# Moving a second depthwise-convolution tap from the Vector engine to GpSimd, with a new scratch tile and re-counted tap semaphores

A Trainium2 kernel in raw Bass, reviewed for correctness before it was run.

## The reference

~~~python
import numpy as np
import jax
import jax.numpy as jnp
def _softmax(x, axis=-1):
    return jax.nn.softmax(x, axis=axis)
def _gelu(x):
    return jax.nn.gelu(x, approximate=True)
def _silu(x):
    return jax.nn.silu(x)
def _sigmoid(x):
    return jax.nn.sigmoid(x)
def _layernorm(x, axis=-1, eps=1e-05):
    m = jnp.mean(x, axis=axis, keepdims=True)
    v = jnp.var(x, axis=axis, keepdims=True)
    return (x - m) / jnp.sqrt(v + eps)
def _scatter_add(tgt, idx, src, axis=0):
    return tgt.at[idx].add(src)
def _segment_sum(src, seg, n):
    return jax.ops.segment_sum(src, seg, n)
kernel_name = 'mk_conv_seq_d1_conv_nchw384_r4_c4e9e3'
def setup_inputs(seed: int=0):
    np.random.seed(seed)
    _w = jnp.asarray
    def _rec_inputs():
        import jax
        import jax.numpy as jnp
        _gk = jax.random.key(seed)
        x = -0.0001476 + 0.9999 * jax.random.normal(jax.random.fold_in(_gk, 1), (32, 96, 56, 56), jnp.float32)
        return x
    x = _rec_inputs()
    def _L0_conv_setup():
        import jax, jax.numpy as jnp
        from jax import lax
        import numpy as np
        DIM = 96
        HEADS = 12
        WS = 7
        HEAD_DIM = DIM // HEADS
        SCALE = HEAD_DIM ** (-0.5)
        HIDDEN = 4 * DIM
        EPS = 1e-05
        _c = np.arange(WS)
        _cf = np.stack(np.meshgrid(_c, _c, indexing='ij'), axis=-1).reshape(-1, 2)
        _rel = _cf[:, None, :] - _cf[None, :, :] + (WS - 1)
        REL_IDX = jnp.asarray(_rel[..., 0] * (2 * WS - 1) + _rel[..., 1])
        def _layernorm(x, g, b):
            mu = x.mean(-1, keepdims=True)
            var = jnp.mean((x - mu) ** 2, axis=-1, keepdims=True)
            return (x - mu) * lax.rsqrt(var + EPS) * g + b
        def _attention(xw, ln_g, ln_b, qkv_w, qkv_b, proj_w, proj_b, bias_table):
            Bw, N, C = xw.shape
            xn = _layernorm(xw, ln_g, ln_b)
            qkv = (xn @ qkv_w.T + qkv_b).reshape(Bw, N, 3, HEADS, HEAD_DIM)
            qkv = qkv.transpose(2, 0, 3, 1, 4)
            q, k, v = (qkv[0], qkv[1], qkv[2])
            attn = jnp.einsum('bhnd,bhmd->bhnm', q * SCALE, k)
            bias = bias_table[REL_IDX]
            attn = attn + bias.transpose(2, 0, 1)[None]
            attn = jax.nn.softmax(attn, axis=-1)
            out = jnp.einsum('bhnm,bhmd->bhnd', attn, v)
            out = out.transpose(0, 2, 1, 3).reshape(Bw, N, C)
            return out @ proj_w.T + proj_b
        key = jax.random.key(seed)
        ks = jax.random.split(key, 8)
        s = 0.02
        return {'x': jax.random.normal(ks[0], (32, DIM, 56, 56), dtype=jnp.float32), 'ln_g': jnp.ones((DIM,), jnp.float32), 'ln_b': jnp.zeros((DIM,), jnp.float32), 'qkv_w': jax.random.normal(ks[1], (3 * DIM, DIM), jnp.float32) * s, 'qkv_b': jnp.zeros((3 * DIM,), jnp.float32), 'proj_w': jax.random.normal(ks[2], (DIM, DIM), jnp.float32) * s, 'proj_b': jnp.zeros((DIM,), jnp.float32), 'bias_table': jax.random.normal(ks[3], ((2 * WS - 1) ** 2, HEADS), jnp.float32) * s, 'conv_w': jax.random.normal(ks[4], (DIM, 1, 3, 3), jnp.float32) * 0.1, 'bn_g': jnp.ones((DIM,), jnp.float32), 'bn_b': jnp.zeros((DIM,), jnp.float32), 'bn_mean': jnp.zeros((DIM,), jnp.float32), 'bn_var': jnp.ones((DIM,), jnp.float32), 'w1': jax.random.normal(ks[5], (HIDDEN, DIM), jnp.float32) * s, 'b1': jnp.zeros((HIDDEN,), jnp.float32), 'w2': jax.random.normal(ks[6], (DIM, HIDDEN), jnp.float32) * s, 'b2': jnp.zeros((DIM,), jnp.float32), 'H': 56, 'W': 56}
    _L0_conv_all = _L0_conv_setup()
    _L0_conv_in = {k: v for k, v in _L0_conv_all.items() if k in ('ln_g', 'ln_b', 'qkv_w', 'qkv_b', 'proj_w', 'proj_b', 'bias_table', 'conv_w', 'bn_g', 'bn_b', 'bn_mean', 'bn_var', 'w1', 'b1', 'w2', 'b2')}
    del _L0_conv_all
    return {'x': x, 'L0_conv_ln_g': _L0_conv_in['ln_g'], 'L0_conv_ln_b': _L0_conv_in['ln_b'], 'L0_conv_qkv_w': _L0_conv_in['qkv_w'], 'L0_conv_qkv_b': _L0_conv_in['qkv_b'], 'L0_conv_proj_w': _L0_conv_in['proj_w'], 'L0_conv_proj_b': _L0_conv_in['proj_b'], 'L0_conv_bias_table': _L0_conv_in['bias_table'], 'L0_conv_conv_w': _L0_conv_in['conv_w'], 'L0_conv_bn_g': _L0_conv_in['bn_g'], 'L0_conv_bn_b': _L0_conv_in['bn_b'], 'L0_conv_bn_mean': _L0_conv_in['bn_mean'], 'L0_conv_bn_var': _L0_conv_in['bn_var'], 'L0_conv_w1': _L0_conv_in['w1'], 'L0_conv_b1': _L0_conv_in['b1'], 'L0_conv_w2': _L0_conv_in['w2'], 'L0_conv_b2': _L0_conv_in['b2']}
def reference(x, L0_conv_ln_g, L0_conv_ln_b, L0_conv_qkv_w, L0_conv_qkv_b, L0_conv_proj_w, L0_conv_proj_b, L0_conv_bias_table, L0_conv_conv_w, L0_conv_bn_g, L0_conv_bn_b, L0_conv_bn_mean, L0_conv_bn_var, L0_conv_w1, L0_conv_b1, L0_conv_w2, L0_conv_b2):
    import jax
    import jax.numpy as jnp
    def _L0_conv_ref(x, ln_g, ln_b, qkv_w, qkv_b, proj_w, proj_b, bias_table, conv_w, bn_g, bn_b, bn_mean, bn_var, w1, b1, w2, b2, H, W):
        import jax, jax.numpy as jnp
        from jax import lax
        import numpy as np
        DIM = 96
        HEADS = 12
        WS = 7
        HEAD_DIM = DIM // HEADS
        SCALE = HEAD_DIM ** (-0.5)
        HIDDEN = 4 * DIM
        EPS = 1e-05
        _c = np.arange(WS)
        _cf = np.stack(np.meshgrid(_c, _c, indexing='ij'), axis=-1).reshape(-1, 2)
        _rel = _cf[:, None, :] - _cf[None, :, :] + (WS - 1)
        REL_IDX = jnp.asarray(_rel[..., 0] * (2 * WS - 1) + _rel[..., 1])
        def _layernorm(x, g, b):
            mu = x.mean(-1, keepdims=True)
            var = jnp.mean((x - mu) ** 2, axis=-1, keepdims=True)
            return (x - mu) * lax.rsqrt(var + EPS) * g + b
        def _attention(xw, ln_g, ln_b, qkv_w, qkv_b, proj_w, proj_b, bias_table):
            Bw, N, C = xw.shape
            xn = _layernorm(xw, ln_g, ln_b)
            qkv = (xn @ qkv_w.T + qkv_b).reshape(Bw, N, 3, HEADS, HEAD_DIM)
            qkv = qkv.transpose(2, 0, 3, 1, 4)
            q, k, v = (qkv[0], qkv[1], qkv[2])
            attn = jnp.einsum('bhnd,bhmd->bhnm', q * SCALE, k)
            bias = bias_table[REL_IDX]
            attn = attn + bias.transpose(2, 0, 1)[None]
            attn = jax.nn.softmax(attn, axis=-1)
            out = jnp.einsum('bhnm,bhmd->bhnd', attn, v)
            out = out.transpose(0, 2, 1, 3).reshape(Bw, N, C)
            return out @ proj_w.T + proj_b
        B, C, H_in, W_in = x.shape
        seq = x.reshape(B, C, H * W).transpose(0, 2, 1)
        shortcut = seq
        if H <= WS and W <= WS:
            out = _attention(seq, ln_g, ln_b, qkv_w, qkv_b, proj_w, proj_b, bias_table)
        else:
            pad_b = -H % WS
            pad_r = -W % WS
            x_pad = x if pad_b == 0 and pad_r == 0 else jnp.pad(x, ((0, 0), (0, 0), (0, pad_b), (0, pad_r)))
            H_pad, W_pad = (H + pad_b, W + pad_r)
            nH, nW = (H_pad // WS, W_pad // WS)
            xw = x_pad.reshape(B, C, nH, WS, nW, WS)
            xw = xw.transpose(0, 2, 4, 3, 5, 1).reshape(B * nH * nW, WS * WS, C)
            ow = _attention(xw, ln_g, ln_b, qkv_w, qkv_b, proj_w, proj_b, bias_table)
            ow = ow.reshape(B, nH, nW, WS, WS, C).transpose(0, 5, 1, 3, 2, 4)
            out_full = ow.reshape(B, C, H_pad, W_pad)
            if pad_b > 0 or pad_r > 0:
                out_full = out_full[:, :, :H, :W]
            out = out_full.reshape(B, C, H * W).transpose(0, 2, 1)
        seq = shortcut + out
        x_local = seq.transpose(0, 2, 1).reshape(B, C, H, W)
        conv = lax.conv_general_dilated(x_local, conv_w, (1, 1), ((1, 1), (1, 1)), dimension_numbers=('NCHW', 'OIHW', 'NCHW'), feature_group_count=DIM)
        scale = (bn_g * lax.rsqrt(bn_var + EPS))[None, :, None, None]
        bn = (conv - bn_mean[None, :, None, None]) * scale + bn_b[None, :, None, None]
        seq2 = bn.reshape(B, C, H * W).transpose(0, 2, 1)
        h = jax.nn.gelu(seq2 @ w1.T + b1, approximate=False)
        seq = seq2 + (h @ w2.T + b2)
        return seq.transpose(0, 2, 1).reshape(B, C, H, W)
    def _gn(v, G=32, eps=1e-05):
        B_, C_, H_, W_ = v.shape
        g = v.reshape(B_, G, C_ // G, H_, W_)
        m = jnp.mean(g, axis=(2, 3, 4), keepdims=True)
        s = jnp.var(g, axis=(2, 3, 4), keepdims=True)
        return ((g - m) / jnp.sqrt(s + eps)).reshape(v.shape)
    def _ln_c(v, eps=1e-06):
        m = jnp.mean(v, axis=1, keepdims=True)
        s = jnp.var(v, axis=1, keepdims=True)
        return (v - m) / jnp.sqrt(s + eps)
    def _ln_t(v, eps=1e-05):
        m = jnp.mean(v, axis=-1, keepdims=True)
        s = jnp.var(v, axis=-1, keepdims=True)
        return (v - m) / jnp.sqrt(s + eps)
    def _to_tokens(v):
        B_, C_, H_, W_ = v.shape
        return v.reshape(B_, C_, H_ * W_).transpose(0, 2, 1)
    def _from_tokens(t, like):
        B_, C_, H_, W_ = like.shape
        return t.transpose(0, 2, 1).reshape(B_, C_, H_, W_)
    x = _L0_conv_ref(x, L0_conv_ln_g, L0_conv_ln_b, L0_conv_qkv_w, L0_conv_qkv_b, L0_conv_proj_w, L0_conv_proj_b, L0_conv_bias_table, L0_conv_conv_w, L0_conv_bn_g, L0_conv_bn_b, L0_conv_bn_mean, L0_conv_bn_var, L0_conv_w1, L0_conv_b1, L0_conv_w2, L0_conv_b2, 56, 56)
    return x
_drawn_inputs = setup_inputs
def setup_inputs(seed=0):
    import zlib
    import numpy as np
    out = dict(_drawn_inputs(seed))
    spreads = {'L0_conv_ln_g': (1.0, 0.6),
     'L0_conv_ln_b': (0.0, 0.8),
     'L0_conv_qkv_b': (0.0, 0.542),
     'L0_conv_proj_b': (0.0, 0.1),
     'L0_conv_bn_g': (1.0, 0.2),
     'L0_conv_bn_b': (0.0, 0.1),
     'L0_conv_bn_mean': (0.0, 0.1),
     'L0_conv_bn_var': (1.0, 0.2),
     'L0_conv_b1': (0.0, 0.1),
     'L0_conv_b2': (0.0, 0.1)}
    factors = {'L0_conv_qkv_w': 8.0, 'L0_conv_proj_w': 2.861, 'L0_conv_bias_table': 8.0}
    for name, (base, spread) in spreads.items():
        noise = np.random.default_rng([zlib.crc32(name.encode()), seed]).standard_normal(out[name].shape)
        drawn = base * np.exp(spread * noise) if base else spread * noise
        out[name] = jnp.asarray(drawn.astype(out[name].dtype))
    for name, factor in factors.items():
        out[name] = (out[name] * factor).astype(out[name].dtype)
    return out
~~~

## The kernel before

This version passed the check below.

~~~python
from contextlib import ExitStack
import numpy as np
import concourse.bass as bass
from concourse import mybir
F32, F16 = mybir.dt.float32, mybir.dt.float16
ALU, ACT, AX = mybir.AluOpType, mybir.ActivationFunctionType, mybir.AxisListType
BATCH, C, SIDE, WS, HEADS = 32, 96, 56, 7, 12
HD = C // HEADS
SCALE = HD ** -0.5
HID = 4 * C
NB = HID // 128
EPS = 1e-5
TOK = WS * WS
NW = SIDE // WS
NP = NW // 2
CT = NW * TOK
CPI = SIDE // WS
CHUNKS = BATCH * CPI
WP = 64
ROWS = 128
MAXROW = ROWS - 1
TERMS = 4 * HD
HIGH = ((2 * TERMS, 0, TOK),)
LOW = ((TERMS, 0, 32), (2 * TERMS + TOK, 32, 14), (3, 46, 1), (7, 47, 1), (11, 48, 1))
NG = HEADS // 4
HT = NP * TOK
PAD = SIDE + 2
CROW = WS * PAD
STEPS = CHUNKS + 8
IMAGE = C * SIDE * SIDE
UP = 256.0
LOADS = 32
UN = CPI
def block_program(nc, x, w_qkv, b_qkv_row, b_v, w_proj, w_proj_rows, b_proj, ln_g, ln_b, bias_q,
                  conv_w, bn_g, bn_b, bn_mean, bn_var, w1, b1, w2, b2, eye, low, half, out):
    ctx = ExitStack()
    with ctx:
        def sb(name, shape, dt=F32):
            return ctx.enter_context(nc.sbuf_tensor(name, shape, dt))
        def sem(name):
            return ctx.enter_context(nc.semaphore(name))
        def sems(name, n):
            return [sem(f"{name}{i}") for i in range(n)]
        wq_h, wq_l = sb("wq_h", [97, 3 * C], F16), sb("wq_l", [97, 3 * C], F16)
        wp = sb("wp", [C, C])
        cols = sb("cols", [C, 24])
        b1_c = sb("b1_c", [128, NB])
        w1_s, w2_s = sb("w1_s", [C, HID]), sb("w2_s", [128, NB, C])
        eye_f, eye_h = sb("eye_f", [128, 128]), sb("eye_h", [128, 128], F16)
        center, avg = sb("center", [C, C]), sb("avg", [C, C])
        hot_f, hot_h = sb("hot_f", [ROWS, WP]), sb("hot_h", [ROWS, WP], F16)
        low_c = sb("low_c", [ROWS, 1])
        half_c = sb("half_c", [128, 2])
        g_c, b_c, bv_c, bng_c, bnb_c, bnm_c, bnv_c, b2_c = (cols[:, i:i + 1] for i in range(8))
        sc_c, cb_c, bvs_c, eps_c = (cols[:, i:i + 1] for i in range(8, 12))
        cw_c = cols[:, 12:21]
        pb_c = cols[:, 21:22]
        x_sb = sb("x_sb", [C, CPI * CT])
        sq = sb("sq", [C, CT])
        rstd = sq
        xn = sb("xn", [C, NW, TOK])
        xh, xl = sb("xh", [97, 2, NW, WP], F16), sb("xl", [97, 2, NW, WP], F16)
        qh, ql, kh, kl = (sb(n, [C, 2, NW * WP], F16) for n in ("qh", "ql", "kh", "kl"))
        k_all = sb("k_all", [ROWS, 4, HEADS, NW * WP], F16)
        q_all = sb("q_all", [ROWS, 4, HEADS, NW * WP], F16)
        v32 = sb("v32", [128, 2, HEADS, NP, 4 * HD])
        mx, mxt = sb("mx", [128, 2, HEADS, NP], F16), sb("mxt", [HEADS * NP, 2, 128], F16)
        p32 = sb("p32", [128, NP, HEADS, TOK])
        o_sb = sb("o_sb", [128, 2, NG, HT])
        ox = sb("ox", [C, 2, 4, HT])
        inv = sb("inv", [C, 2, HT])
        ximg = sb("ximg", [C, PAD * PAD + 4])
        s2 = sb("s2", [97, 2, CT])
        g = sb("g", [128, NB, CT])
        y = sb("y", [97, 2, CT])
        bias_f = p32[:, 0, :, :]
        bias_h, bias_p = (o_sb[:, i, :, :].rearrange("p g t -> p (g t)").bitcast(F16)[:, 0:HEADS * TOK].rearrange("p (h t) -> p h t", t=TOK) for i in range(2))
        rows_f, wq_f = y[:, 0, 0:3 * C], y[:, 1, 0:3 * C]
        wq = g[0:97, 2, 0:3 * C]
        wpn_f = ox[:, 0, 0, 0:C]
        st_ps = ctx.enter_context(nc.psum_tensor("st_ps", [128, 2, 512], F32))
        sm_ps = ctx.enter_context(nc.psum_tensor("sm_ps", [128, 2, 512], F32))
        o_ps = ctx.enter_context(nc.psum_tensor("o_ps", [128, 512], F32))
        a_ps = ctx.enter_context(nc.psum_tensor("a_ps", [128, 512], F32))
        b_ps = ctx.enter_context(nc.psum_tensor("b_ps", [128, 512], F32))
        d_ps = ctx.enter_context(nc.psum_tensor("d_ps", [128, 512], F32))
        mxt_ps = sm_ps[0:HEADS * NP, 0, 0:64].bitcast(F16)
        HH = HEADS // 2
        HALF = HH * TOK
        loaded = sem("loaded")
        dve_setup, act_setup, pe_setup, pool_setup = sem("dve_setup"), sem("act_setup"), sem("pe_setup"), sem("pool_setup")
        ready, shift_done, blank = sem("ready"), sem("shift_done"), sem("blank")
        x_in = sems("x_in", 4)
        exp_in = sems("exp_in", 4)
        row_in = sems("row_in", 2)
        stored = sems("stored", 2)
        xc_done, sq_done, var_done, lnv_done, rstd_done, xn_done = (sem(n) for n in (
            "xc_done", "sq_done", "var_done", "lnv_done", "rstd_done", "xn_done"))
        xh_done, xl_done = sem("xh_done"), sem("xl_done")
        q_done, k_done, qh_done, kh_done, ql_done, kl_done = (sem(n) for n in (
            "q_done", "k_done", "qh_done", "kh_done", "ql_done", "kl_done"))
        v_done, v32_done = sem("v_done"), sem("v32_done")
        sm_done, max_done, mxt_done, mxt_out = sem("sm_done"), sem("max_done"), sem("mxt_done"), sem("mxt_out")
        st_done, p_done = sem("st_done"), sem("p_done")
        pv_done, o_done, ln_done, inv_done, norm_done = (sem(n) for n in ("pv_done", "o_done", "ln_done", "inv_done", "norm_done"))
        turn = sem("turn")
        o_in = sems("o_in", 2)
        proj_done, sum_done = sem("proj_done"), sem("sum_done")
        tap0_done, tap_done = sem("tap0_done"), sem("tap_done")
        hid_done, g_done = sem("hid_done"), sem("g_done")
        mlp_done, y_done = sem("mlp_done"), sem("y_done")
        def real(st, lag):
            u, e = st
            return not isinstance(u, int) or 0 <= UN * u + e - lag < CHUNKS
        def wait(eng, s, st, lag, per=1, k=None):
            u, e = st
            v = u * (UN * per) + ((e - lag) * per + (per if k is None else k))
            if not isinstance(v, int) or v > 0:
                eng.wait_ge(s, v)
        def wait_ring(eng, ring, st, lag, per=16):
            u, e = st
            n = len(ring)
            v = u * (UN // n * per) + ((e - lag) // n + 1) * per
            if not isinstance(v, int) or v > 0:
                eng.wait_ge(ring[(e - lag) % n], v)
        def place(st, lag):
            u, e = st
            return u + (e - lag) // UN, (e - lag) % UN
        def dram_place(st, lag):
            u, e = st
            img, r = (e - lag) // UN, (e - lag) % UN
            if isinstance(u, int):
                return (u + img) * IMAGE, 0, r * CT
            return nc.sync.snap((u - 1) * IMAGE), img + 1, r * CT
        def run(eng, step):
            for e in range(UN):
                step((0, e))
            with eng.Fori(1, CHUNKS // UN - 1) as u:
                for e in range(UN):
                    step((u, e))
            for s in range(CHUNKS - UN, STEPS):
                step((s // UN, s % UN))
        def dram_rows(t, at):
            base, img, col = at
            rows = t.rearrange("b c h w -> (b c h w)")[bass.ds(base, (img + 1) * IMAGE)].rearrange("(b c k) -> b c k", b=img + 1, c=C)
            return rows[img, :, col:col + CT]
        def words(ap):
            dims = " ".join("abcdefgh"[:len(ap.shape) - 1])
            flat = ap.rearrange(f"p {dims} -> p ({dims})")
            return flat if ap.dtype == F32 or ap.shape[-1] % 2 else flat.bitcast(F32)
        def by_windows(ap):
            return ap.rearrange("c (r w k) -> c w r k", w=NW, k=WS)
        def image_rows(st, lag, dy, dx):
            at = place(st, lag)[1] * CROW + dy * PAD + dx
            return ximg[:, at:at + CROW].rearrange("c (r q) -> c r q", q=PAD)[:, :, 0:SIDE]
        block = ctx.enter_context(nc.Block())
        @block.sync
        def _(sp):
            loads = [
                (wq_f[0:C, :], w_qkv), (rows_f[96:97, :], b_qkv_row), (pb_c, b_proj),
                (bv_c, b_v), (wpn_f, w_proj), (wp[:, :], w_proj_rows), (g_c, ln_g), (b_c, ln_b), (bng_c, bn_g), (bnb_c, bn_b),
                (bnm_c, bn_mean), (bnv_c, bn_var), (b2_c, b2), (cw_c, conv_w), (b1_c[:, :], b1), (w1_s[:, :], w1),
                (w2_s[:, :, :], w2), (eye_f[:, :], eye),
                (low_c[:, :], low), (half_c[:, :], half),
            ]
            for row, key, n in HIGH + LOW:
                loads.append((bias_f[row:row + n, :, :], bias_q[key:key + n]))
                loads.append((hot_f[row:row + n, :], eye[key:key + n, 0:WP]))
            sp.wait_ge(blank, 3)
            for dst, src in loads:
                sp.dma_start(dst, src).then_inc(loaded, 16)
            assert len(loads) == LOADS
            sp.wait_ge(loaded, 16 * LOADS)
            def load(c):
                sp.dma_start(x_sb[:, c * CT:(c + 1) * CT], dram_rows(x, (0, 0, c * CT))).then_inc(x_in[c % 4], 16)
            load(0)
            load(1)
            for r in stored:
                sp.sem_inc(r, 16)
            sp.wait_ge(ready, 4)
            def held(v):
                return v if isinstance(v, int) else nc.sync.snap(v)
            def count(st, lag, per=1):
                u, e = st
                return held(u * (UN * per) + (e - lag + 1) * per)
            def wait_for(s, v):
                if not isinstance(v, int) or v > 0:
                    sp.wait_ge(s, v)
            def term(t, n, st, part):
                c = st[1] - 1
                sp.dma_start(t[n:TERMS:4, c % 4, :, :], part[:, c % 2, :]).then_inc(exp_in[c % 4], 16)
            def step(st):
                e = st[1]
                c1, c3, c6, c8 = (count(st, lag) for lag in (1, 3, 6, 8))
                x_at, out_at = dram_place(st, -2), dram_place(st, 8)
                if real(st, 3):
                    wait_for(mxt_out, c3)
                    sp.dma_start(q_all[MAXROW:MAXROW + 1, (e - 3) % 4, :, :].rearrange("p h (n c) -> p (h n) c", c=2 * WP),
                                 mxt[:, (e - 3) % 2, :]).then_inc(row_in[(e - 3) % 2], 16)
                if real(st, -2):
                    wait_for(sum_done, c6)
                    sp.dma_start(x_sb[:, x_at[2]:x_at[2] + CT], dram_rows(x, x_at)).then_inc(x_in[(e + 2) % 4], 16)
                if real(st, 1):
                    wait_for(kh_done, c1)
                    term(k_all, 0, st, kh)
                    term(k_all, 2, st, kh)
                    wait_for(qh_done, c1)
                    term(q_all, 0, st, qh)
                    term(q_all, 1, st, qh)
                    wait_for(kl_done, c1)
                    term(k_all, 1, st, kl)
                if real(st, 8):
                    wait_for(y_done, c8)
                if real(st, 1):
                    wait_for(ql_done, c1)
                    term(q_all, 2, st, ql)
                if real(st, 8):
                    sp.dma_start(dram_rows(out, out_at), y[0:C, e % 2, :]).then_inc(stored[e % 2], 16)
            run(sp, step)
            for r in stored:
                sp.wait_ge(r, 16 * (CHUNKS // 2 + 1))
        @block.tensor
        def _(pe):
            mm = nc.tensor.matmul
            def three(o, sh, sl, mh, ml, start=True, stop=True):
                mm(o, sh, mh, start=start, stop=False)
                mm(o, sh, ml, start=False, stop=False)
                return mm(o, sl, mh, start=False, stop=stop)
            pe.wait_ge(loaded, 16 * LOADS)
            mm(a_ps[96:97, 0:3 * C], b_c, wq_f[0:C, :], start=True, stop=True)
            mm(b_ps[0:C, 0:1], wq_f[0:C, 2 * C:], b_c, start=True, stop=True).then_inc(pe_setup, 1)
            pe.wait_ge(shift_done, 1)
            mm(d_ps[0:C, 0:1], wpn_f, bvs_c, start=True, stop=True).then_inc(pe_setup, 1)
            pe.wait_ge(shift_done, 2)
            for k in range(NB):
                last = mm(st_ps[:, 0, k:k + 1], w1_s[:, k * 128:(k + 1) * 128], cb_c, start=True, stop=True)
            last.then_inc(pe_setup, 1)
            pe.wait_ge(ready, 4)
            def exp_scores(st, lag, q):
                if not real(st, lag):
                    return
                r = (st[1] - lag) % 4
                if q == 0:
                    wait_ring(pe, row_in, st, lag)
                wait(pe, p_done, st, lag, NP, q)
                for h in range(HEADS):
                    for w in range(2):
                        n, c0 = (2 * q + w) * WP, h % HH * TOK
                        last = mm(st_ps[64 * w:64 * w + TOK, h // HH, c0:c0 + TOK], k_all[:, r, h, n:n + TOK],
                                  q_all[:, r, h, n:n + TOK], start=True, stop=True)
                last.then_inc(st_done, 1)
            def max_scores(st, lag, p):
                if not real(st, lag):
                    return
                if p == 0:
                    wait_ring(pe, exp_in, st, lag, 6 * 16)
                    wait(pe, mxt_out, st, lag + 1)
                wait(pe, max_done, st, lag, NP, p)
                r = (st[1] - lag) % 4
                for h in range(HEADS):
                    for w in range(2):
                        n, c0 = (2 * p + w) * WP, h % HH * TOK
                        last = mm(sm_ps[64 * w:64 * w + TOK, h // HH, c0:c0 + TOK], q_all[0:MAXROW, r, h, n:n + TOK],
                                  k_all[0:MAXROW, r, h, n:n + TOK], start=True, stop=True)
                last.then_inc(sm_done, 1)
            def values_times_p(st, lag, q):
                if not real(st, lag):
                    return
                if q == 0:
                    wait(pe, v32_done, st, lag)
                wait(pe, p_done, st, lag, NP, q + 1)
                if q % 2 == 0:
                    wait(pe, o_done, st, lag, 2, q // 2)
                r = (st[1] - lag) % 2
                for g3 in range(NG):
                    for c4 in range(4):
                        h, at = 4 * g3 + c4, (2 * g3 + q % 2) * TOK
                        last = mm(o_ps[32 * c4:32 * c4 + 32, at:at + TOK], v32[:, r, h, q, :], p32[:, q, h, :], start=True, stop=True)
                last.then_inc(pv_done, 1)
            def centred(st):
                if not real(st, 0):
                    return
                wait_ring(pe, x_in, st, 0)
                wait(pe, ql_done, st, 1)
                r = place(st, 0)[1]
                mm(d_ps[0:C, 0:CT], center[:, :], x_sb[:, r * CT:(r + 1) * CT], start=True, stop=True).then_inc(xc_done, 1)
            def variance(st):
                if not real(st, 0):
                    return
                wait(pe, sq_done, st, 0)
                wait(pe, y_done, st, 8)
                mm(a_ps[0:C, 0:CT], avg[:, :], sq[:, :], start=True, stop=True).then_inc(var_done, 1)
            def queries(st):
                if not real(st, 1):
                    return
                wait(pe, xl_done, st, 1)
                if real(st, 8):
                    wait(pe, g_done, st, 8, NB, 2)
                r = (st[1] - 1) % 2
                three(d_ps[0:C, 0:CT], wq_h[:, 0:C], wq_l[:, 0:C], xh[:, r, :, 0:TOK], xl[:, r, :, 0:TOK]).then_inc(q_done, 1)
            def keys(st):
                if not real(st, 1):
                    return
                if real(st, 8):
                    wait(pe, g_done, st, 8, NB, 3)
                else:
                    wait(pe, kl_done, st, 2)
                    wait(pe, v32_done, st, 3)
                    wait(pe, sum_done, st, 6)
                r = (st[1] - 1) % 2
                three(b_ps[0:C, 0:CT], wq_h[:, C:2 * C], wq_l[:, C:2 * C], xh[:, r, :, 0:TOK], xl[:, r, :, 0:TOK]).then_inc(k_done, 1)
            def values(st):
                if not real(st, 2):
                    return
                if real(st, 1):
                    wait(pe, kl_done, st, 1)
                else:
                    wait(pe, g_done, st, 8, NB, 3)
                r = (st[1] - 2) % 2
                for n in range(NP):
                    s_h, s_l = (t[0:C, r, 2 * n:2 * n + 2, :].rearrange("c w n -> c (w n)") for t in (xh, xl))
                    last = three(b_ps[:, 0:NP * C].rearrange("p (h n d) -> p n h d", n=NP, d=HD)[:, n], s_h, s_l, wq_h[0:C, 2 * C:], wq_l[0:C, 2 * C:])
                last.then_inc(v_done, 1)
            def projection(st):
                if not real(st, 5):
                    return
                wait(pe, norm_done, st, 5)
                if real(st, 2):
                    wait(pe, v32_done, st, 2)
                else:
                    wait(pe, g_done, st, 8, NB, 3)
                for w in range(2):
                    o = b_ps[0:C, 0:CT].rearrange("c (r n w k) -> c w n r k", r=WS, w=2, k=WS)[:, w]
                    last = mm(o, wp[:, :], ox[:, (st[1] - 5) % 2, w, :].rearrange("c (n r k) -> c n r k", n=NP, k=WS), start=True, stop=True)
                last.then_inc(proj_done, 1)
            def hidden(st, lag, k):
                if not real(st, lag):
                    return
                if k == 0:
                    wait(pe, tap_done, st, lag, 8)
                    if real(st, 0):
                        wait(pe, lnv_done, st, 0)
                    else:
                        wait(pe, y_done, st, 8)
                elif k == 1:
                    if real(st, 0):
                        wait(pe, xn_done, st, 0)
                    elif real(st, 1):
                        wait(pe, ql_done, st, 1)
                    else:
                        wait(pe, g_done, st, 8, NB, 2)
                elif real(st, 6):
                    wait(pe, sum_done, st, 6)
                t = (a_ps, d_ps, b_ps)[k]
                mm(t[:, 0:CT], w1_s[:, k * 128:(k + 1) * 128], s2[0:C, (st[1] - lag) % 2, :], start=True, stop=True)\
                    .then_inc(hid_done, 1)
            def second(st, k):
                if not real(st, 8):
                    return
                wait(pe, g_done, st, 8, NB, k + 1)
                last = mm(a_ps[0:C, 0:CT], w2_s[:, k, :], g[:, k, :], start=k == 0, stop=k == NB - 1)
                if k == NB - 1:
                    last.then_inc(mlp_done, 1)
            def maxima_rows(st):
                if not real(st, 2):
                    return
                nc.tensor.transpose(mxt_ps, mx[:, st[1] % 2, :, :].rearrange("p h n -> p (h n)"), eye_h[:, :])\
                  .then_inc(mxt_done, 1)
            def step(st):
                hidden(st, 8, 2)
                max_scores(st, 2, 0)
                exp_scores(st, 4, 3)
                queries(st)
                keys(st)
                max_scores(st, 2, 1)
                second(st, 0)
                second(st, 1)
                values_times_p(st, 4, 2)
                values_times_p(st, 4, 3)
                max_scores(st, 2, 2)
                exp_scores(st, 3, 0)
                values(st)
                second(st, 2)
                centred(st)
                max_scores(st, 2, 3)
                exp_scores(st, 3, 1)
                variance(st)
                projection(st)
                exp_scores(st, 3, 2)
                values_times_p(st, 3, 0)
                if real(st, 2):
                    wait(pe, max_done, st, 2, NP)
                values_times_p(st, 3, 1)
                maxima_rows(st)
                hidden(st, 7, 0)
                hidden(st, 7, 1)
            run(pe, step)
        @block.scalar
        def _(act):
            af = nc.scalar.activation
            act.preload_act_table_set("natural_log_exp_and_others")
            act.wait_ge(loaded, 16 * LOADS)
            act.wait_ge(dve_setup, 1)
            af(sc_c, bnv_c, ACT.Ln, bias=eps_c).then_inc(act_setup, 1)
            act.wait_ge(act_setup, 1)
            af(sc_c, sc_c, ACT.Exp, scale=-0.5).then_inc(act_setup, 1)
            act.wait_ge(ready, 4)
            def exp(st, lag, q):
                if not real(st, lag):
                    return
                wait(act, st_done, st, lag, NP, q + 1)
                wait(act, pv_done, st, lag + 1, NP, q + 1)
                af(p32[:, q, :, :].rearrange("p (b h) n -> p b h n", b=2),
                   st_ps[:, :, 0:HALF].rearrange("p b (h n) -> p b h n", n=TOK), ACT.Exp).then_inc(p_done, 1)
            def inverses(st):
                if not real(st, 5):
                    return
                wait_ring(act, o_in, st, 5, 64)
                wait(act, norm_done, st, 6)
                af(inv[:, :, :], ox[:, (st[1] - 5) % 2, 2:4, :], ACT.Ln).then_inc(ln_done, 1)
                wait(act, ln_done, st, 5)
                af(inv[:, :, :], inv[:, :, :], ACT.Exp, scale=-1.0).then_inc(inv_done, 1)
            def outputs(st, lag, half):
                if not real(st, lag):
                    return
                wait(act, pv_done, st, lag, NP, 2 * half + 2)
                if half == 0:
                    wait_ring(act, o_in, st, lag + 2, 64)
                af(o_sb[:, (st[1] - lag) % 2, :, 2 * half * TOK:(2 * half + 2) * TOK],
                   o_ps[:, 0:2 * NG * TOK].rearrange("p (g n) -> p g n", g=NG), ACT.Identity).then_inc(o_done, 1)
            def high_part(st, ps, dst, done, out_):
                if not real(st, 1):
                    return
                wait_ring(act, exp_in, st, 3, 6 * 16)
                wait(act, done, st, 1)
                af(dst[:, (st[1] - 1) % 2, :].rearrange("c (w t) -> c w t", t=WP)[:, :, 0:TOK],
                   ps[0:C, 0:CT].rearrange("c (w t) -> c w t", t=TOK), ACT.Identity, scale=1 / UP).then_inc(out_, 1)
            def gelu(st, lag, k):
                if not real(st, lag):
                    return
                wait(act, hid_done, st, lag, NB, k + 1)
                af(g[:, k, :], (a_ps, d_ps, b_ps)[k][:, 0:CT], ACT.Gelu, bias=b1_c[:, k:k + 1]).then_inc(g_done, 1)
            def step(st):
                gelu(st, 8, 1)
                gelu(st, 8, 2)
                if real(st, 8):
                    act.preload_act_table_set("natural_log_exp_and_others")
                exp(st, 4, 3)
                inverses(st)
                high_part(st, b_ps, kh, k_done, kh_done)
                high_part(st, d_ps, qh, q_done, qh_done)
                outputs(st, 4, 1)
                exp(st, 3, 0)
                if real(st, 0):
                    wait(act, xc_done, st, 0)
                    wait(act, xn_done, st, 1)
                    af(sq[:, :], d_ps[0:C, 0:CT], ACT.Square).then_inc(sq_done, 1)
                exp(st, 3, 1)
                if real(st, 0):
                    wait(act, var_done, st, 0)
                    af(rstd[:, :], a_ps[0:C, 0:CT], ACT.Ln, bias=eps_c).then_inc(lnv_done, 1)
                    wait(act, lnv_done, st, 0)
                    af(rstd[:, :], rstd[:, :], ACT.Exp, scale=-0.5).then_inc(rstd_done, 1)
                if real(st, 0):
                    wait(act, xn_done, st, 0)
                    wait(act, v_done, st, 2)
                    af(xh[0:C, st[1] % 2, :, 0:TOK], xn[:, :, :], ACT.Identity).then_inc(xh_done, 1)
                exp(st, 3, 2)
                outputs(st, 3, 0)
                gelu(st, 7, 0)
            run(act, step)
        @block.gpsimd
        def _(pool):
            tt = nc.gpsimd.tensor_tensor
            for t in (q_all, xh, xl, qh, ql, kh, kl, v32):
                nc.gpsimd.memset(words(t[:]), 0.0)
            nc.gpsimd.memset(ximg[:, :], 0.0).then_inc(pool_setup, 1)
            pool.wait_ge(pool_setup, 1)
            nc.gpsimd.memset(xh[96:97, :, :, :], 1.0).then_inc(pool_setup, 1)
            pool.wait_ge(pool_setup, 2)
            pool.sem_inc(ready, 1)
            pool.wait_ge(ready, 4)
            def step(st):
                r = (st[1] - 1) % 2
                r4 = (st[1] - 4) % 2
                if real(st, 1):
                    wait(pool, xh_done, st, 1)
                    tt(xl[0:C, r, :, 0:TOK], xn[:, :, :], xh[0:C, r, :, 0:TOK], ALU.subtract).then_inc(xl_done, 1)
                if real(st, 6):
                    wait(pool, sum_done, st, 6)
                    wait(pool, y_done, st, 8)
                    tt(s2[0:C, st[1] % 2, :].rearrange("c (r q) -> c r q", q=SIDE), image_rows(st, 6, 0, 0),
                       cw_c[:, 0:1].unsqueeze(2).broadcast_to([C, WS, SIDE]), ALU.mult).then_inc(tap0_done, 1)
                if real(st, 4):
                    wait(pool, proj_done, st, 6)
                    wait(pool, o_done, st, 4, 2)
                    pool.sem_inc(turn, 1)
                    for x4 in range(4):
                        nc.gpsimd.dma_start(ox[:, r4, x4, :], o_sb[x4::4, r4, :, :]).then_inc(o_in[r4], 16)
            run(pool, step)
        @block.vector
        def _(dve):
            v = nc.vector
            at = [0]
            def link(ins):
                at[0] += 1
                ins.then_inc(dve_setup, 1)
                dve.wait_ge(dve_setup, at[0])
            link(v.memset(eps_c, EPS))
            v.memset(bias_f, 0.0).then_inc(blank, 1)
            v.memset(hot_f[:, :], 0.0).then_inc(blank, 1)
            dve.wait_ge(blank, 2)
            v.memset(hot_f[96:ROWS, 0:TOK], -1.0).then_inc(blank, 1)
            link(v.memset(avg[:, :], 1.0 / C))
            dve.wait_ge(loaded, 16 * LOADS)
            dve.wait_ge(pe_setup, 1)
            link(v.tensor_tensor(bvs_c, b_ps[0:C, 0:1], bv_c, ALU.add))
            dve.sem_inc(shift_done, 1)
            dve.wait_ge(act_setup, 2)
            link(v.tensor_tensor(sc_c, sc_c, bng_c, ALU.mult))
            link(v.tensor_tensor(cb_c, bnm_c, sc_c, ALU.mult))
            link(v.tensor_tensor(cb_c, bnb_c, cb_c, ALU.subtract))
            dve.sem_inc(shift_done, 1)
            v.tensor_scalar(cw_c, cw_c, sc_c, None, ALU.mult)
            v.tensor_tensor(b2_c, b2_c, cb_c, ALU.add)
            v.tensor_scalar(wq[0:C, :], wq_f[0:C, :], g_c, None, ALU.mult)
            v.tensor_copy(eye_h[:, :], eye_f[:, :])
            v.tensor_scalar(center[:, :], eye_f[0:C, 0:C], -1.0 / C, None, ALU.add)
            link(v.tensor_tensor(wq[96:97, :], a_ps[96:97, 0:3 * C], rows_f[96:97, :], ALU.add))
            link(v.tensor_scalar(wq[:, 0:C], wq[:, 0:C], SCALE, None, ALU.mult))
            dve.wait_ge(pe_setup, 2)
            v.tensor_tensor(pb_c, d_ps[0:C, 0:1], pb_c, ALU.add)
            dve.wait_ge(pe_setup, 3)
            link(v.tensor_tensor(b1_c[:, :], b1_c[:, :], st_ps[:, 0, 0:NB], ALU.add))
            for t in (st_ps, sm_ps):
                v.memset(t[:, :, 0:HALF], 0.0)
            link(v.tensor_scalar(wq_h[:, :], wq, UP, None, ALU.mult))
            v.scalar_tensor_tensor(wq_l[:, :], wq, UP, wq_h[:, :], ALU.mult, ALU.subtract)
            v.tensor_copy(hot_h[:, :], hot_f[:, :])
            link(v.tensor_copy(bias_h, bias_f))
            link(v.scalar_tensor_tensor(bias_p, bias_h, low_c[:, :], bias_f, ALU.mult, ALU.add))
            dve.wait_ge(pool_setup, 2)
            for r in range(4):
                v.tensor_copy(k_all[:, r, :, :].rearrange("p h (w t) -> p (h w) t", t=WP),
                              hot_h[:, :].unsqueeze(1).broadcast_to([ROWS, HEADS * NW, WP]))
                v.tensor_copy(q_all[:, r, :, :].rearrange("p h (w t) -> p h w t", t=WP)[:, :, :, 0:TOK],
                              bias_p.unsqueeze(2).broadcast_to([ROWS, HEADS, NW, TOK]))
            for r in range(2):
                for w in range(2):
                    last = v.memset(v32[64 * w:64 * w + TOK, r, :, :, :].rearrange("p h n (d x) -> p (h n d) x", x=4)[:, :, 2 + w], 1.0)
            link(last)
            dve.sem_inc(ready, 3)
            def maxima(st, lag, p):
                if not real(st, lag):
                    return
                wait(dve, sm_done, st, lag, NP, p + 1)
                v.tensor_reduce(mx[:, (st[1] - lag) % 2, :, p].rearrange("p (b h) -> p b h", b=2),
                                sm_ps[:, :, 0:HALF].rearrange("p b (h n) -> p b h n", n=TOK), AX.X, ALU.max)\
                 .then_inc(max_done, 1)
            def normalise(st):
                if not real(st, 5):
                    return
                r = (st[1] - 5) % 2
                wait(dve, inv_done, st, 5)
                v.tensor_tensor(ox[:, r, 0:2, :], ox[:, r, 0:2, :], inv[:, :, :], ALU.mult).then_inc(norm_done, 1)
            def tap(st, lag, k):
                if not real(st, lag):
                    return
                acc = s2[0:C, (st[1] - lag) % 2, :].rearrange("c (r q) -> c r q", q=SIDE)
                if k == 1:
                    wait(dve, tap0_done, st, lag)
                else:
                    wait(dve, tap_done, st, lag, 8, k - 1)
                if k == 6 and real(st, 6):
                    wait(dve, sum_done, st, 6)
                v.scalar_tensor_tensor(acc, image_rows(st, lag, k // 3, k % 3), cw_c[:, k:k + 1], acc, ALU.mult, ALU.add)\
                 .then_inc(tap_done, 1)
            def low_part(st, ps, hi, dst, done, out_):
                if not real(st, 1):
                    return
                wait(dve, done, st, 1)
                r = (st[1] - 1) % 2
                v.scalar_tensor_tensor(dst[:, r, :].rearrange("c (w t) -> c w t", t=WP)[:, :, 0:TOK],
                                       ps[0:C, 0:CT].rearrange("c (w t) -> c w t", t=TOK), 1 / UP,
                                       hi[:, r, :].rearrange("c (w t) -> c w t", t=WP)[:, :, 0:TOK],
                                       ALU.mult, ALU.subtract).then_inc(out_, 1)
            def step(st):
                e = st[1]
                tap(st, 7, 2)
                maxima(st, 2, 0)
                tap(st, 7, 3)
                tap(st, 7, 4)
                maxima(st, 2, 1)
                tap(st, 7, 5)
                normalise(st)
                low_part(st, b_ps, kh, kl, kh_done, kl_done)
                tap(st, 7, 6)
                low_part(st, d_ps, qh, ql, qh_done, ql_done)
                maxima(st, 2, 2)
                tap(st, 7, 7)
                if real(st, 2):
                    wait(dve, v_done, st, 2)
                    wait(dve, pv_done, st, 4, NP)
                    v.tensor_tensor(v32[:, e % 2, :, :, :].rearrange("p h n (d x) -> p (h n d) x", x=4)[:, :, 0:2],
                                    b_ps[:, 0:NP * C].unsqueeze(2).broadcast_to([128, NP * C, 2]),
                                    half_c[:, :].unsqueeze(1).broadcast_to([128, NP * C, 2]), ALU.mult).then_inc(v32_done, 1)
                if real(st, 8):
                    wait(dve, mlp_done, st, 8)
                    wait_ring(dve, stored, st, 8)
                    v.scalar_tensor_tensor(y[0:C, e % 2, :], a_ps[0:C, 0:CT], b2_c, s2[0:C, e % 2, :], ALU.add, ALU.add)\
                     .then_inc(y_done, 1)
                maxima(st, 2, 3)
                tap(st, 7, 8)
                if real(st, 0):
                    wait(dve, rstd_done, st, 0)
                    wait(dve, xl_done, st, 1)
                    v.tensor_tensor(xn[:, :, :].rearrange("c w (r k) -> c w r k", k=WS), by_windows(d_ps[0:C, 0:CT]),
                                    by_windows(rstd[:, :]), ALU.mult).then_inc(xn_done, 1)
                tap(st, 6, 1)
                if real(st, 5):
                    wait(dve, proj_done, st, 5)
                    r = place(st, 5)[1]
                    at = r * CROW + PAD + 1
                    v.scalar_tensor_tensor(ximg[:, at:at + CROW].rearrange("c (r q) -> c r q", q=PAD)[:, :, 0:SIDE],
                                           b_ps[0:C, 0:CT].rearrange("c (r q) -> c r q", q=SIDE), pb_c,
                                           x_sb[:, r * CT:(r + 1) * CT].rearrange("c (r q) -> c r q", q=SIDE),
                                           ALU.add, ALU.add).then_inc(sum_done, 1)
                if real(st, 2):
                    wait(dve, mxt_done, st, 2)
                    wait_ring(dve, row_in, st, 4)
                    v.tensor_copy(mxt[:, e % 2, :], mxt_ps).then_inc(mxt_out, 1)
            run(dve, step)
def kernel(x, L0_conv_ln_g, L0_conv_ln_b, L0_conv_qkv_w, L0_conv_qkv_b, L0_conv_proj_w, L0_conv_proj_b,
           L0_conv_bias_table, L0_conv_conv_w, L0_conv_bn_g, L0_conv_bn_b, L0_conv_bn_mean, L0_conv_bn_var,
           L0_conv_w1, L0_conv_b1, L0_conv_w2, L0_conv_b2):
    import concourse.bacc as bacc
    from concourse.bass_utils import run_bass_kernel_spmd
    def a(v):
        return np.asarray(v)
    order = np.arange(C).reshape(HEADS, HD).T.reshape(-1)
    perm = np.concatenate([order, C + order, 2 * C + np.arange(C)])
    at = np.stack(np.meshgrid(np.arange(WS), np.arange(WS), indexing="ij"), -1).reshape(-1, 2)
    rel = at[:, None] - at[None] + WS - 1
    bias = a(L0_conv_bias_table)[rel[..., 0] * (2 * WS - 1) + rel[..., 1]]
    w_qkv, b_qkv, w_proj = a(L0_conv_qkv_w), a(L0_conv_qkv_b), a(L0_conv_proj_w).T
    low = np.zeros((ROWS, 1), np.float32)
    for row, key, n in LOW:
        low[row:row + n] = -1.0
    half = np.zeros((128, 2), np.float32)
    for w in range(2):
        half[64 * w:64 * w + TOK, w] = 1 / UP
    col = lambda v: a(v).reshape(C, 1)
    arrays = {
        "x": a(x),
        "w_qkv": w_qkv.T[:, perm],
        "b_qkv_row": b_qkv[perm].reshape(1, -1),
        "b_v": col(b_qkv[2 * C:]),
        "w_proj": w_proj,
        "w_proj_rows": w_proj.reshape(NG, 4, HD, C).transpose(1, 2, 0, 3).reshape(C, C),
        "b_proj": col(L0_conv_proj_b),
        "ln_g": col(L0_conv_ln_g), "ln_b": col(L0_conv_ln_b),
        "bias_q": bias.transpose(1, 2, 0),
        "conv_w": a(L0_conv_conv_w).reshape(C, 9),
        "bn_g": col(L0_conv_bn_g), "bn_b": col(L0_conv_bn_b), "bn_mean": col(L0_conv_bn_mean), "bn_var": col(L0_conv_bn_var),
        "w1": a(L0_conv_w1).T, "b1": a(L0_conv_b1).reshape(NB, 128).T,
        "w2": a(L0_conv_w2).T.reshape(NB, 128, C).transpose(1, 0, 2), "b2": col(L0_conv_b2),
        "eye": np.eye(128, dtype=np.float32),
        "low": low, "half": half,
    }
    arrays = {f"in_{k}": np.ascontiguousarray(v) for k, v in arrays.items()}
    nc = bacc.Bacc("TRN2", target_bir_lowering=False, num_devices=1)
    args = [nc.dram_tensor(k, v.shape, mybir.dt.from_np(v.dtype), kind="ExternalInput").ap() for k, v in arrays.items()]
    args.append(nc.dram_tensor("out_0", (BATCH, C, SIDE, SIDE), F32, kind="ExternalOutput").ap())
    block_program(nc, *args)
    r = run_bass_kernel_spmd(nc, [arrays], core_ids=[0])
    return r.results[0]["out_0"]
~~~

## The change

The Vector engine carried eight of the nine taps of the 3x3 depthwise convolution. This version gives GpSimd both tap 0 and tap 1: it multiplies each by its per-channel weight with `tensor_scalar`, one into `s2` and one into a new tile `t1`, and adds them. The Vector engine then starts at tap 2 in the next step, so `tap0_done` counts three per chunk and `tap_done` seven. The aim is to shorten the Vector engine's step by one whole-chunk instruction.

~~~diff
--- before.py
+++ after.py
@@ -70,8 +70,9 @@
         ox = sb("ox", [C, 2, 4, HT])
         inv = sb("inv", [C, 2, HT])
         ximg = sb("ximg", [C, PAD * PAD + 4])
         s2 = sb("s2", [97, 2, CT])
+        t1 = sb("t1", [C, CT])
         g = sb("g", [128, NB, CT])
         y = sb("y", [97, 2, CT])
         bias_f = p32[:, 0, :, :]
         bias_h, bias_p = (o_sb[:, i, :, :].rearrange("p g t -> p (g t)").bitcast(F16)[:, 0:HEADS * TOK].rearrange("p (h t) -> p h t", t=TOK) for i in range(2))
@@ -336,9 +337,9 @@
             def hidden(st, lag, k):
                 if not real(st, lag):
                     return
                 if k == 0:
-                    wait(pe, tap_done, st, lag, 8)
+                    wait(pe, tap_done, st, lag, 7)
                     if real(st, 0):
                         wait(pe, lnv_done, st, 0)
                     else:
                         wait(pe, y_done, st, 8)
@@ -486,12 +487,17 @@
                 if real(st, 1):
                     wait(pool, xh_done, st, 1)
                     tt(xl[0:C, r, :, 0:TOK], xn[:, :, :], xh[0:C, r, :, 0:TOK], ALU.subtract).then_inc(xl_done, 1)
                 if real(st, 6):
+                    acc = s2[0:C, st[1] % 2, :].rearrange("c (r q) -> c r q", q=SIDE)
                     wait(pool, sum_done, st, 6)
                     wait(pool, y_done, st, 8)
-                    tt(s2[0:C, st[1] % 2, :].rearrange("c (r q) -> c r q", q=SIDE), image_rows(st, 6, 0, 0),
-                       cw_c[:, 0:1].unsqueeze(2).broadcast_to([C, WS, SIDE]), ALU.mult).then_inc(tap0_done, 1)
+                    pool.sem_inc(turn, 1)
+                    nc.gpsimd.tensor_scalar(acc, image_rows(st, 6, 0, 0), cw_c[:, 0:1], None, ALU.mult).then_inc(tap0_done, 1)
+                    nc.gpsimd.tensor_scalar(t1[:, :].rearrange("c (r q) -> c r q", q=SIDE), image_rows(st, 6, 0, 1), cw_c[:, 1:2], None, ALU.mult)\
+                      .then_inc(tap0_done, 1)
+                    wait(pool, tap0_done, st, 6, 3, 2)
+                    tt(acc, acc, t1[:, :].rearrange("c (r q) -> c r q", q=SIDE), ALU.add).then_inc(tap0_done, 1)
                 if real(st, 4):
                     wait(pool, proj_done, st, 6)
                     wait(pool, o_done, st, 4, 2)
                     pool.sem_inc(turn, 1)
@@ -566,12 +572,12 @@
             def tap(st, lag, k):
                 if not real(st, lag):
                     return
                 acc = s2[0:C, (st[1] - lag) % 2, :].rearrange("c (r q) -> c r q", q=SIDE)
-                if k == 1:
-                    wait(dve, tap0_done, st, lag)
+                if k == 2:
+                    wait(dve, tap0_done, st, lag, 3)
                 else:
-                    wait(dve, tap_done, st, lag, 8, k - 1)
+                    wait(dve, tap_done, st, lag, 7, k - 2)
                 if k == 6 and real(st, 6):
                     wait(dve, sum_done, st, 6)
                 v.scalar_tensor_tensor(acc, image_rows(st, lag, k // 3, k % 3), cw_c[:, k:k + 1], acc, ALU.mult, ALU.add)\
                  .then_inc(tap_done, 1)
@@ -615,9 +621,8 @@
                     wait(dve, rstd_done, st, 0)
                     wait(dve, xl_done, st, 1)
                     v.tensor_tensor(xn[:, :, :].rearrange("c w (r k) -> c w r k", k=WS), by_windows(d_ps[0:C, 0:CT]),
                                     by_windows(rstd[:, :]), ALU.mult).then_inc(xn_done, 1)
-                tap(st, 6, 1)
                 if real(st, 5):
                     wait(dve, proj_done, st, 5)
                     r = place(st, 5)[1]
                     at = r * CROW + PAD + 1
~~~

## The check

The check is the build for the chip, then a run in the instruction-level simulator with its race detector on. The run must end, and the outputs must be finite and agree with the reference within bounds. The ways it can end:

A. it passes
B. a data race: two accesses to the same memory (SBUF, PSUM or DRAM) that nothing orders, a PSUM bank conflict among them
C. a semaphore race: a wait that different increments can meet, or an increment or clear that is not ordered with a wait and can change what the wait sees
D. deadlock or hang: instructions wait on each other for ever, whether the build finds the cycle, the simulator stops, or the run times out
E. NaN or inf turns up in an output or on the way
F. wrong values: finite, but they differ from the reference by more than the check allows
G. a read of memory that was never written or still holds another tile's data, or an access out of bounds
H. the build refuses the kernel: no space, an operand or instruction that the hardware rules do not allow, or a check of the builder such as low-precision accumulation
I. the chip stops the program with an error

## The review, before the run

Here s is the step and c the chunk; GpSimd handles c = s-6.

**Semaphore counts.**
- `tap0_done` rises three times per chunk: two `tensor_scalar` and the add.
- GpSimd's `wait(pool, tap0_done, st, 6, 3, 2)` asks for 3c+2, so both products are complete before the add reads them.
- Tap 2's `wait(dve, tap0_done, st, lag, 3)` asks for 3c+3, the add.
- `tap_done` now has seven increments (k = 2..8). Tap 3 waits for 7c+1, tap 8 for 7c+6, and `hidden` for 7c+7, the seventh.
- No wait with the old factor 8 remains. Each semaphore is raised by one engine in order, so no foreign increment can satisfy a wait.
- `turn` is raised more often but nobody waits on it.

**`s2`.** GpSimd writes slot s%2 after `wait(pool, y_done, st, 8)`. That is the last reader of chunk s-8 in the slot; PE's `hidden` reads precede y through `g_done` and `mlp_done`. Vector taps follow `tap0_done`, and PE follows `tap_done`.

**`ximg`.**
- Both GpSimd taps have dy=0 and read padded rows 7r..7r+6, from chunks c-1 and c. `sum_done` for chunk c covers them.
- With `tap(st, 6, 1)` gone, the Vector engine can write sum s-5 while GpSimd reads c. That write starts at (r+1)*406+59, while the read ends by r*406+404. At the image wrap it writes rows 1..7 against reads of rows 49..55. Both cases are disjoint.
- Row 7r is overwritten at step s+6 at the earliest. The Vector engine has waited for GpSimd's step s by step s+1.
- Tap 2's own read after the sum is ordered through GpSimd's `sum_done` wait and then `tap0_done`.

**Lost ordering.** `sum_done` of step s used to imply that GpSimd's tap of step s had finished. Its waiters are the x load, `hidden` k=2, early `keys`, the Vector engine's own tap 6, and GpSimd itself. The first three need only `x_sb` or `b_ps` to be free, so they lose nothing.

**`t1`, the least trusted place.**
- It has one slot. GpSimd's add of step s reads it, and the second `tensor_scalar` of step s+1 overwrites it.
- From s+1 = 8 on, `y_done` orders this. The y of step s+1 comes after tap 2 of step s+1 in the Vector stream, and tap 2 waited for step s's add.
- At step 7 the `y_done` value is 7-8+1 = 0, so no wait is issued. `sum_done` >= 2 and `xh_done` >= 7 do not depend on step 6's add.
- That single pair rests on GpSimd's program order. It is a write after a read on the same partitions of the same engine, with the `xl` subtract and the first product between them.
- The Trainium skill's GPSIMD page says each core keeps its own 16 partitions and starts an instruction after finishing its share of the previous one. The unsafe case it describes is reading partitions another core wrote. This pair is therefore sound, unless the detector demands a semaphore even here.

**Deadlock.** GpSimd step s needs y of Vector step s and the sum of Vector step s-1. The Vector engine needs step s's taps only at step s+1, which is looser than before. In the tail, chunk 255 gets GpSimd taps at step 261 and Vector taps at 262, inside STEPS = 264.

**Space.** The declared tiles total about 192,000 bytes per partition, and `t1` adds 1,568. That stays below the roughly 208 KiB the skill's SBUF page gives as usable.

**Shapes and initialisation.** `acc`, `image_rows` and the `t1` view are all [96, 7, 56] fp32. `t1` is fully written before each read. `cw_c[:, 0:1]` and `cw_c[:, 1:2]` are [C, 1] fp32 scalars, scaled before `ready`.

**Operands.** All GpSimd operands are in SBUF. `tensor_scalar` with a per-partition scalar is new on this engine here, a small build risk.

**Numerics.** The products and sum order are the same in fp32.

Chances: A 76%, B 13%, C 2%, D 2%, E 1%, F 1%, G 1%, H 3%, I 1%.
Forecast: A.

## The result

The version failed with a data race.

~~~text
RaceCondition: Single-core race (core 0)
WRITE(t1) without proper synchronization with prior op READ(t1) which is Pool instruction #32, but this WRITE is only synchronized with Pool instructions through #31.
Prior Instruction I-9406 :  PL TensorTensor wait:S[tap0_done]>=2 out=[dt.float32@s2_set:[[784, 96], [1, 392]]] in=[dt.float32@s2_set:[[784, 96], [1, 392]], dt.float32@t1_set:[[392, 96], [1, 392]]] op=AluOpType.add  update:S[tap0_done]++1
Current Instruction I-9419 :  PL TensorScalarPtr out=[dt.float32@t1_set:[[392, 96], [1, 392]]] in=[dt.float32@ximg_set+407:[[3368, 96], [58, 7], [1, 56]], dt.float32@cols_set+13:[[24, 96], [1, 1]]] op0=AluOpType.mult reverse0=False op1=AluOpType.bypass reverse1=False apply_transpose=False is_tensor_scalar_addr=False is_scalar_tensor_tensor=False is_tensor_tensor_scan=False negate_second_output=False  update:S[tap0_done]++1
~~~

## The repair

A later version passed the same check. Against the failing version:

~~~diff
--- before.py
+++ after.py
@@ -491,6 +491,7 @@
                     acc = s2[0:C, st[1] % 2, :].rearrange("c (r q) -> c r q", q=SIDE)
                     wait(pool, sum_done, st, 6)
                     wait(pool, y_done, st, 8)
+                    wait(pool, tap0_done, st, 7, 3)
                     pool.sem_inc(turn, 1)
                     nc.gpsimd.tensor_scalar(acc, image_rows(st, 6, 0, 0), cw_c[:, 0:1], None, ALU.mult).then_inc(tap0_done, 1)
                     nc.gpsimd.tensor_scalar(t1[:, :].rearrange("c (r q) -> c r q", q=SIDE), image_rows(st, 6, 0, 1), cw_c[:, 1:2], None, ALU.mult)\
~~~

## Why

**The fault.** `t1` has one slot, declared by `t1 = sb("t1", [C, CT])`. In each step GpSimd writes it with the second product, then reads it in `tt(acc, acc, t1[:, :]...)`. Between steps 6 and 7, nothing makes the next step's product wait until that add has completed.

**Which trips the message names.**
- The prior instruction waits for `S[tap0_done]>=2`. `wait(pool, tap0_done, st, 6, 3, 2)` asks for 3(s-6)+2, which is 2 only at s = 6. It is the add of chunk 0.
- The current instruction reads `ximg_set+407`. `image_rows` starts at place * CROW + dx, with CROW = 7 * 58 = 406 and dx = 1. Place 1 gives 407.
- On the first reuse of `t1`, that is the second product of step 7, chunk 1.

**What step 7 had waited for.** Before that write, GpSimd passes these waits in step 7:
- `wait(pool, xh_done, st, 1)` asks for 7. ScalarE made that increment in its step 6, without needing GpSimd's step-6 add.
- `wait(pool, sum_done, st, 6)` asks for 2. The Vector engine made that increment in its step 6. There `tap(st, 7, ...)` is not yet real, so the Vector engine had not waited on `tap0_done`.
- `wait(pool, y_done, st, 8)` asks for 7 - 8 + 1 = 0, and `wait` emits nothing for a value that is not positive.

The waits at the end of step 6, on `proj_done` and `o_done`, do not depend on the add either. GpSimd's last wait on its own work was the add's own wait for 2, which covers the two products but not the add. This fits the message: the write is "only synchronized with Pool instructions through #31", and the add is #32.

**Why later steps differ.** At step 8, `y_done` must reach 1. The Vector engine makes that increment after `tap(st, 7, 2)` of step 8, which waited for `tap0_done` >= 6, the add of step 7. From there on the same chain orders every pair. By this derivation only the pair of steps 6 and 7 is open. No run lists all pairs, because the report shows one.

**The repair.** It adds one line, `wait(pool, tap0_done, st, 7, 3)`. The value is 3(s-7)+3. At step 6 that is 0 and no wait is issued. At step 7 it is 3, the increment of chunk 0's add. At step s it is 3(s-6), the last increment of the previous step, so every previous read of `t1` has completed before the new product. GpSimd raises `tap0_done` itself and earlier in its stream, so the wait cannot form a cycle.

The line adds a true completion edge between the two accesses, so it does more than quiet the report. At step 7 no other wait gives that edge. From step 8 on it repeats what `y_done` already implies.

One other part of the change helped to open the pair. Before it, `tap(st, 6, 1)` waited on `tap0_done` ahead of the sum in the Vector stream, so `sum_done` of step 6 implied that GpSimd's tap of step 6 had completed. With that call removed and tap 2's wait in the next step, `sum_done` >= 2 no longer implies it. None of the other parts had to be undone. The factor 7 in `hidden` and `tap`, the wait for 3 at tap 2, the removed `tap(st, 6, 1)`, the added `pool.sem_inc(turn, 1)` and the GpSimd `tensor_scalar` all stay in the version that passed.

**Not settled.** Two slots of `t1` would also remove the pair, since step 8 overwriting step 6's slot already has `y_done`. That form was not run.

## On a chip

Probably only the checker objects, but no chip run is shown. The Trainium skill's GPSIMD page says that each core keeps its own 16 partitions and starts the next instruction after finishing its share of the one before, and here the add and the later product use the same partitions. That the old values of `t1` are therefore always read in time is inferred from that page.

## The review in hindsight

The review found the exact pair, the zero-valued `y_done` wait at step 7 and the two waits that do not cover the add. It named `t1` as the least trusted place, then chose A with B at 13%.

The step that went wrong is "This pair is therefore sound, unless the detector demands a semaphore even here." It answered a question about the chip, while the check is a detector that needs a completion edge. The open condition was left at low odds without being looked up in the code.

The code bears on that condition. The change itself puts `wait(pool, tap0_done, st, 6, 3, 2)` between two GpSimd instructions. The setup has `pool.wait_ge(pool_setup, 1)` before a second GpSimd memset overwrites part of `xh`. ScalarE waits on its own `lnv_done` before its in-place `Exp`. These lines treat program order on one engine as insufficient, an overwrite included, and the step-7 pair had only program order.

The rest held: the semaphore counts, `s2`, `ximg`, space and operands all stayed unchanged in the version that passed.

## What to carry to other kernels

When a change adds a one-slot scratch tile that one engine writes and reads each trip, find the completion wait that orders this trip's write after the last trip's read. The run above shows that the race detector did not accept GpSimd's program order in its place. If the order comes through another engine's semaphore, compute that wait's value on the first reuse: a lagged wait that evaluates to 0 orders nothing (the `wait` helper here does not emit it), so the pipeline's fill can be open while the steady state is closed.
